# A change to a kernel

A Trainium2 kernel in raw Bass. Each change is traced through the code before it is run; then its result is given, and at the end why.

## The inputs

From the reference program:

~~~python
kernel_name = 'mk_decoder_preln_d1_seqx_r4_12dfd0'
~~~

The reference program's inputs, by name, type and shape:

~~~text
x: float32 [8, 256, 256]
ctx_1024: float32 [8, 256, 256]
mask_BxSxS2_bk1: bool [8, 256, 256]
L0_attn_W_K: float32 [16, 64, 256]
L0_attn_W_Q: float32 [16, 64, 256]
L0_attn_W_V: float32 [16, 64, 256]
L0_attn_W_O: float32 [256, 1024]
L0_xattn_wq: float32 [256, 256]
L0_xattn_bq: float32 [256]
L0_xattn_wk: float32 [256, 256]
L0_xattn_bk: float32 [256]
L0_xattn_wv: float32 [256, 256]
L0_xattn_bv: float32 [256]
L0_xattn_wo: float32 [256, 256]
L0_xattn_bo: float32 [256]
L0_ffn_router_w: float32 [8, 256]
L0_ffn_router_b: float32 [8]
L0_ffn_w1: float32 [8, 2048, 256]
L0_ffn_b1: float32 [8, 2048]
L0_ffn_w2: float32 [8, 256, 1024]
L0_ffn_b2: float32 [8, 256]
~~~

## The kernel

This version passes the check below. Parts that the changes do not touch are left out, as marked.

~~~python
from contextlib import ExitStack
import concourse.bass as bass
from concourse import mybir
F32 = mybir.dt.float32
BF16 = mybir.dt.bfloat16
I32 = mybir.dt.int32
U8 = mybir.dt.uint8
ALU = mybir.AluOpType
ACT = mybir.ActivationFunctionType
AX_X = mybir.AxisListType.X
P = 128
B, S, D = 8, 256, 256
T = S // P
KT = D // P
H, DH = 16, 64
PAIRS = H // 2
CDH = D // H
HPC = P // CDH
GROUP = 4
E, HID = 8, 1024
TOK = B * S
EPS = 1e-5
BIG = 1e30
XBIG = 1e20
REGION = TOK + P
NTILE = 2 * TOK // P + E - 1
NTAB = NTILE + 1
PAIRED = (NTILE - 3) // 2
L1_ORDER = (0, 2, 1, 3)
ROW = D + E + 1
U = 2 * H
S_RING, P_RING = 3, 8
T_RING = 4
QK_FILLS, FILLS = 8, 12
FILL_BANK = (3, 4, 5, 0, 1, 2, 3, 5, 0, 1, 3, 5)
ROUTER_AT = {0: (0, 1), 1: (2,), 2: (3,), 7: (4, 5), 8: (6, 7), 9: (8, 9), 10: (10, 11), 11: (12, 13),
             12: (14, 15, 16), 14: (17, 18), 15: (19, 20), 16: (21, 22), 17: (23, 24), 18: (25, 26, 27)}
ROUTER_STEPS = 28
RSTD_AT, TURN_AT, EVAC_AT, LOGITS_AT, EXP_AT, RANK_AT = 0, 4, 4, 6, 13, 15
LAG_T, LAG_V = 3, 5
class Signal:
    def __init__(self, sem, per, off=0):
        self.sem, self.per, self.off = sem, per, off
    def at(self, b, n):
        return b * self.per + (n + self.off)
def build(nc, x, ctx_t, mask, wq, wk, wv, wo, cwq, cwk, cwv, cwo, cbq, cbk, cbv, cbo,
          rw, rb, w1, b1, w2, b2, out):
    stack = ExitStack()
    with stack:
        def sb(name, shape, dt=F32):
            return stack.enter_context(nc.sbuf_tensor(name, shape, dt))
        def sig(name, per, off=0):
            return Signal(stack.enter_context(nc.semaphore(name)), per, off)
        bank = [stack.enter_context(nc.psum_tensor(f"bank{i}", [P, 512], F32)) for i in range(8)]
        dispatched = nc.dram_tensor("dispatched", [E * REGION + P, ROW], F32).ap()
        w_qkv = sb("w_qkv", [P, 3, KT, H * DH])
# ... lines 57 to 66 left out
        before = sb("before", [P, P], BF16)
        ones = sb("ones", [P, P], BF16)
        neg_half = sb("neg_half", [P, T])
        rev = sb("rev", [P, T, E])
        region0 = sb("region0", [P, T, E])
        token = sb("token", [P, T], I32)
        pad_rows = sb("pad_rows", [P, ROW])
        x_in = sb("x_in", [P, T, D])
        x_norm = sb("x_norm", [P, T, D])
        x_norm_T = sb("x_norm_T", [P, KT, S])
        ctxT_in = sb("ctxT_in", [P, KT, S])
        mask_in = sb("mask_in", [P, T, S], U8)
        cmask = sb("cmask", [P, T, S])
        xn = sb("xn", [P, T, D])
        xnT = sb("xnT", [P, KT, S])
        q_pad = sb("q_pad", [P, PAIRS, 2, S])
        k_T = sb("k_T", [P, PAIRS, S])
        v_sb = sb("v_sb", [P, T, H * DH])
        z_T = sb("z_T", [P, PAIRS, S])
        x1 = sb("x1", [P, T, D])
        cq_T = sb("cq_T", [P, KT, S])
        cq_pad = sb("cq_pad", [P, KT, HPC, S])
# ... lines 89 to 110 left out
        v2 = sb("v2", [P, T])
        mi = sb("mi", [P, T])
        e2 = sb("e2", [P, T])
        pw1 = sb("pw1", [P, T])
        pw2 = sb("pw2", [P, T])
        run = sb("run", [P, E])
        rank = sb("rank", [P, T, E])
        slotf = sb("slotf", [P, 2, T])
        slot_i = sb("slot_i", [P, 2, T], I32)
        w1_ring = sb("w1_ring", [P, 2, KT * 2 * HID])
        w2_ring = sb("w2_ring", [P, 2, (HID // P) * D])
        b2_ring = sb("b2_ring", [P, 2, D])
        prob = w1_ring[:, 1, :].rearrange("p (k n) -> p k n", n=512)
        prob_T = w2_ring[:, 1, :].rearrange("p (k n) -> p k n", n=512)
        b1_ring = cq_pad[:].rearrange("p k h s -> p (k h s)").rearrange("p (r n) -> p r n", r=2)
        arena = w_qkv[:].rearrange("p a k n -> p (a k n)")
        hb = [arena[:, 2048 * i:2048 * (i + 1)] for i in range(2)]
        hsil = arena[:, 4096:5120]
        xe_T = [arena[:, 5120 + 256 * i:5376 + 256 * i] for i in range(2)]
        arena2 = q_pad[:].rearrange("p a k n -> p (a k n)")
        hid = [arena2[:, 1024 * i:1024 * (i + 1)] for i in range(2)]
        hid_T = arena2[:, 2048:3072]
        y1 = arena2[:, 3072:3328]
        y2 = [arena2[:, 3328 + 256 * i:3584 + 256 * i] for i in range(2)]
        xe = [buf[:].rearrange("p a b -> p (a b)")[:, 0:ROW] for buf in (ctxT_in, x_in)]
        tails = x_norm_T[:].rearrange("p a b -> p (a b)")[:, 0:NTAB * (E + 1)].rearrange("p (j e) -> p j e", j=NTAB)
        ids = sb("ids", [P, 1], I32)
        cnt_i = sb("cnt_i", [1, E], I32)
        til_i = sb("til_i", [1, E], I32)
        til_f = sb("til_f", [1, E])
        one8 = sb("one8", [1, E])
        cum_f = sb("cum_f", [1, E])
        cum_i = sb("cum_i", [1, E], I32)
        jj = sb("jj", [1, NTAB])
        ge, get_ = (v_sb[0:1, i, 0:NTAB * E].rearrange("p (j e) -> p j e", j=NTAB) for i in range(2))
        ef = sb("ef", [1, NTAB])
        fin_t = sb("fin_t", [1, NTAB])
        lt8 = sb("lt8", [1, NTAB])
        loc = sb("loc", [1, NTAB])
        e7 = sb("e7", [1, NTAB])
        rowf = sb("rowf", [1, NTAB])
        tile_e = sb("tile_e", [1, NTAB], I32)
        tile_slot = sb("tile_slot", [1, NTAB], I32)
        tile_row = sb("tile_row", [1, NTAB], I32)
        qk_in = sig("qk_in", 0)
        v_in = sig("v_in", 0)
        w_in = sig("w_in", 0)
        ident_ready = sig("ident_ready", 0)
        q_zeroed = sig("q_zeroed", 0)
        consts = sig("consts", 0)
        passed = sig("passed", 0)
        x_loaded = sig("x_loaded", 16)
        x_norm_loaded = sig("x_norm_loaded", 16)
        ctx_loaded = sig("ctx_loaded", 16)
        mask_loaded = sig("mask_loaded", 16)
        ln_chain = [sig(f"ln{i}_chain", 2) for i in (1, 2, 3)]
        var_ready = [sig(f"var{i}_ready", 1) for i in (1, 2, 3)]
        rstd_ready = [sig(f"rstd{i}_ready", 1) for i in (1, 2, 3)]
        xn_ready = [sig(f"xn{i}_ready", 1) for i in (1, 2, 3)]
        turned = [sig(f"turned{i}", 1) for i in (1, 2, 3)] + [sig("ctx_turned", 1)]
        xnT_ready = [sig(f"xn{i}T_ready", 1) for i in (1, 2, 3)] + [sig("ctxT_ready", 1)]
        fill_done = sig("fill_done", FILLS)
        q_evac = sig("q_evac", 8)
        kv_evac = sig("kv_evac", 8)
        scores_ready = sig("scores_ready", U)
        masked_ready = sig("masked_ready", U, 3)
        exp_ready = sig("exp_ready", U)
        recip_ready = sig("recip_ready", H)
        norm_ready = sig("norm_ready", H)
        pt_ready = sig("pt_ready", U, P_RING)
        pt_evac_act = sig("pt_evac_act", U // 4, 4)
        pt_evac_dve = sig("pt_evac_dve", U - U // 4, 4)
        pv_done = sig("pv_done", U, T_RING)
        o_evac = sig("o_evac", PAIRS + H // GROUP, 2)
        attn_out = sig("attn_out", 1)
# ... lines 186 to 213 left out
        table_chain = stack.enter_context(nc.semaphore("table_chain"))
        pads_done = sig("pads_done", 0)
        w_loaded = sig("w_loaded", 48)
# ... lines 217 to 232 left out
        NW = 12
        def evacs(u):
            return (u + 1) // 4, u + 1 - (u + 1) // 4
        def wait_evac(eng, b, u):
            if u % 4 == 3:
                eng.wait_ge(pt_evac_act.sem, pt_evac_act.at(b, evacs(u)[0]))
            else:
                eng.wait_ge(pt_evac_dve.sem, pt_evac_dve.at(b, evacs(u)[1]))
        def blocks(u):
            return 3 if u < H else 4
        def before_ring(u, ring):
            return u - ring + 1 if u % H >= ring else u - u % H
        def fill_bank(n):
            return bank[FILL_BANK[n]]
        block = stack.enter_context(nc.Block())
        @block.sync
        def _(sp):
            sp.sem_inc(x2_free.sem, 1)
            sp.dma_start(x_norm[:], x[0]).then_inc(x_norm_loaded.sem, 16)
            sp.dma_start(w_qkv[:, 0], wq).then_inc(qk_in.sem, 16)
            sp.dma_start(w_qkv[:, 1], wk).then_inc(qk_in.sem, 16)
            sp.dma_start(w_qkv[:, 2], wv).then_inc(v_in.sem, 16)
            sp.dma_start(wo_sb[:], wo).then_inc(w_in.sem, 16)
            for i, w in enumerate((cwq, cwk, cwv, cwo)):
# ... lines 257 to 265 left out
            sp.dma_start(dispatched[E * REGION:E * REGION + P, :], pad_rows[:]).then_inc(pads_done.sem, 16)
            def load_w(e):
                slot = e % 2
                sp.dma_start(w1_ring[:, bass.ds(slot, 1), :], w1[bass.ds(e, 1)].rearrange("e p n -> p e n")).then_inc(w_loaded.sem, 16)
                sp.dma_start(w2_ring[:, bass.ds(slot, 1), :], w2[bass.ds(e, 1)].rearrange("e p n -> p e n")).then_inc(w_loaded.sem, 16)
                sp.dma_start(b2_ring[:, bass.ds(slot, 1), :],
                             b2[bass.ds(e, 1), :].rearrange("e n -> () e n").broadcast_to((P, 1, D))).then_inc(w_loaded.sem, 16)
            def load_b1(e):
                sp.dma_start(b1_ring[:, bass.ds(e % 2, 1), :],
                             b1[bass.ds(e, 1), :].rearrange("e n -> () e n").broadcast_to((P, 1, 2 * HID))).then_inc(b1_loaded.sem, 16)
            def came(e):
                sp.wait_ge(w_loaded.sem, w_loaded.at(e, 48))
                sp.sem_inc(passed.sem, 1)
                sp.wait_ge(b1_loaded.sem, b1_loaded.at(e, 16))
                sp.sem_inc(passed.sem, 1)
            sp.dma_start(x_in[:], x[0]).then_inc(x_loaded.sem, 16)
            sp.dma_start(ctxT_in[:], ctx_t[0]).then_inc(ctx_loaded.sem, 16)
            sp.dma_start(mask_in[:], mask[0]).then_inc(mask_loaded.sem, 16)
            load_w(0)
            def batch(b, last=False):
                if not last:
                    sp.wait_ge(turned[0].sem, turned[0].at(b, 1))
                    sp.dma_start(x_norm[:], x[b + 1]).then_inc(x_norm_loaded.sem, 16)
                    sp.wait_ge(x1_done.sem, x1_done.at(b, 1))
                    sp.dma_start(x_in[:], x[b + 1]).then_inc(x_loaded.sem, 16)
                    sp.wait_ge(ckv_done.sem, ckv_done.at(b, 2))
                    sp.dma_start(ctxT_in[:], ctx_t[b + 1]).then_inc(ctx_loaded.sem, 16)
                sp.wait_ge(cq_evac.sem, cq_evac.at(b, 2))
                for h8 in range(HPC):
                    r = slice(h8 * CDH, (h8 + 1) * CDH)
                    sp.dma_start(cq_pad[r, :, h8, :], cq_T[r, :, :]).then_inc(cq_spread.sem, 16)
                if not last:
                    sp.wait_ge(cmask_ready.sem, cmask_ready.at(b, 1))
                    sp.dma_start(mask_in[:], mask[b + 1]).then_inc(mask_loaded.sem, 16)
                sp.wait_ge(x2_ready.sem, x2_ready.at(b, 1))
                sp.dma_start(out[bass.ds(b * S, S), :].rearrange("(t p) d -> p t d", p=P), x2[:]).then_inc(x2_stored.sem, 16)
                sp.wait_ge(x2_stored.sem, x2_stored.at(b, 16))
                sp.sem_inc(x2_free.sem, 1)
            with sp.Fori(0, B - 1) as b:
                batch(b)
            batch(B - 1, last=True)
            load_b1(0)
            sp.wait_ge(tables.sem, 1)
            with sp.Fori(0, E // 2) as e:
                n = sp.value_load(cnt_i[0:1, bass.ds(e, 1)], min_val=0, max_val=TOK)
                sp.dma_start(dispatched[bass.ds(e * REGION + n, P), :], pad_rows[:]).then_inc(pads_done.sem, 16)
            came(0)
            sp.wait_ge(xt_ready.sem, 1)
            load_w(1)
            load_b1(1)
            sp.wait_ge(tables.sem, 2)
            with sp.Fori(2, E) as e:
                n = sp.value_load(cum_i[0:1, bass.ds(e - 2, 1)], min_val=0, max_val=NTILE)
                sp.wait_ge(y1_ready.sem, n + 1)
# ... lines 320 to 324 left out
        def _(pool):
# ... lines 326 to 329 left out
            g.affine_select(out=ident[:], in_=ident[:], compare_op=ALU.not_equal, fill=1.0, base=0,
                            pattern=[[-1, P]], channel_multiplier=1).then_inc(ident_ready.sem, 1)
            g.memset(q_pad[:], 0.0).then_inc(q_zeroed.sem, 1)
            def rsqrt(b, n):
                pool.wait_ge(var_ready[n - 1].sem, var_ready[n - 1].at(b, 1))
                g.tensor_tensor(rstd[:], ve[:], neg_half[:], ALU.pow).then_inc(rstd_ready[n - 1].sem, 1)
# ... lines 336 to 363 left out
            def scatter(b):
                pool.wait_ge(rows_ready.sem, rows_ready.at(b, 1))
                pool.wait_ge(slots_ready.sem, slots_ready.at(b, 1))
                pool.sem_inc(passed.sem, 1)
                for k in range(2):
                    for t in range(T):
                        g.indirect_dma_start(dispatched[:, :], bass.IndirectOffsetOnAxis(ap=slot_i[:, k, t:t + 1], axis=0),
                                             rows[:, t, :], None).then_inc(scattered.sem, 16)
            def batch(b, first=False, last=False):
                for h in range(H):
                    k = h % P_RING
                    pool.wait_ge(recip_ready.sem, recip_ready.at(b, h + 1))
                    for t, cols in enumerate((slice(0, P), slice(P, 3 * P))):
                        ins = g.tensor_tensor(prob[:, k, cols], prob[:, k, cols],
                                              recip[:, k, t:t + 1].broadcast_to((P, (t + 1) * P)), ALU.mult)
                    ins.then_inc(norm_ready.sem, 1)
                    if h == RSTD_AT and not first:
                        rsqrt(b - 1, 3)
                if not last:
                    rsqrt(b + 1, 1)
                if not first:
                    scatter(b - 1)
                rsqrt(b, 2)
                pool.wait_ge(xn_ready[1].sem, xn_ready[1].at(b, 1))
                for t in range(T):
                    ins = g.tensor_tensor(x1[:, t], x1[:, t], cbo_sb[:], ALU.add)
                ins.then_inc(x1b_done.sem, 1)
                pool.wait_ge(mask_loaded.sem, mask_loaded.at(b, 16))
                pool.sem_inc(passed.sem, 1)
                g.tensor_scalar(cmask[:], mask_in[:], XBIG, None, ALU.mult).then_inc(cmask_ready.sem, 1)
                if not first:
                    pool.wait_ge(scattered.sem, scattered.at(b - 1, 64))
                    pool.sem_inc(rows_free.sem, 1)
# ... lines 397 to 404 left out
            def copy_tail(i, c):
                pool.wait_ge(xe_loaded[c % 2].sem, xe_loaded[c % 2].at(i, 16 * (c // 2 + 1)))
                g.tensor_copy(tails[:, bass.ds(i * 2 + c, 1), :].rearrange("p o n -> p (o n)").bitcast(I32),
                              xe[c % 2][:, D:ROW].bitcast(I32)).then_inc(tail_copied.sem, 1)
            def add_out(j, p, first=False):
# ... lines 410 to 412 left out
                pool.wait_ge(tail_copied.sem, tail_copied.at(j, 1))
                g.tensor_copy(ids[:], tails[:, bass.ds(j, 1), E:E + 1].rearrange("p o n -> p (o n)").bitcast(I32)).then_inc(ids_ready.sem, 1)
                pool.wait_ge(y2_ready.sem, y2_ready.at(j, 1))
                pool.sem_inc(passed.sem, 1)
# ... lines 417 to 423 left out
            add_out(0, 0, first=True)
            with pool.Fori(0, PAIRED) as i:
                copy_tail(i, 3)
                add_out(i * 2 + 1, 1)
# ... lines 428 to 430 left out
            add_out(NTILE - 1, 0)
            pool.wait_ge(added.sem, 16 * NTILE)
        @block.scalar
        def _(act):
            a = nc.scalar
            act.sem_inc(o_evac.sem, 2)
            act.sem_inc(pt_evac_act.sem, 4)
            def evac_xnT(b, n, src):
                act.wait_ge(turned[n - 1].sem, turned[n - 1].at(b, 1))
                dst = x_norm_T if n == 1 else xnT
                a.copy(dst[:].rearrange("p k s -> p (k s)"), src[:]).then_inc(xnT_ready[n - 1].sem, 1)
            def evac_q(b, f):
                act.wait_ge(fill_done.sem, fill_done.at(b, 2 * f + 1))
                src = fill_bank(2 * f)[:].rearrange("p (c s) -> p c s", c=2)
                for par in range(2):
                    r = slice(64 * par, 64 * par + 64)
                    a.mul(q_pad[r, 2 * f:2 * f + 2, par, :], src[r], -float(DH) ** -0.5).then_inc(q_evac.sem, 1)
            def exps(b, u):
                k = u % H % P_RING
                act.wait_ge(masked_ready.sem, masked_ready.at(b, u + 1))
                w = P if u < H else S
                for t in range(T):
                    lo = t * w
                    hi = lo + w if u >= H else (t + 1) * (t + 2) // 2 * P
                    pr = prob[:, k, lo:hi]
                    if u < H:
                        ins = a.activation(pr, pr, ACT.Exp, bias=nmax[:, k, t:t + 1], scale=-1.0,
# ... lines 458 to 461 left out
            def evac_pt(b, u):
                n = blocks(u) * P
                act.wait_ge(pt_ready.sem, pt_ready.at(b, u + 1))
                act.wait_ge(pv_done.sem, pv_done.at(b, before_ring(u, T_RING)))
                a.copy(prob_T[:, u % H % T_RING, 0:n], bank[4 + u % 2][:, 0:n]).then_inc(pt_evac_act.sem, 1)
            def heads(b, u0, router=False):
                for s in range(u0, u0 + H + LAG_V + 1):
                    if s < u0 + H:
                        exps(b, s)
                    if router and s == EVAC_AT:
                        evac_xnT(b - 1, 3, bank[3])
                    if router and s == EXP_AT:
                        exp_difference(b - 1)
                    u = s - LAG_T
                    if u0 <= u < u0 + H and u % 4 == 3:
                        evac_pt(b, u)
                    u = s - LAG_V - 1
                    if u >= u0 and u0 < H and u % 2 == 1:
                        act.wait_ge(pv_done.sem, pv_done.at(b, u + 1))
                        j = u // 2
                        a.copy(z_T[:, j], bank[6 + j % 2][:, 0:S]).then_inc(o_evac.sem, 1)
                    if u >= u0 and u0 >= H and u % GROUP == GROUP - 1:
                        act.wait_ge(pv_done.sem, pv_done.at(b, u + 1))
                        j = PAIRS + (u - H) // GROUP
                        a.copy(o_T[:, j - PAIRS], bank[6 + j % 2][:, 0:S]).then_inc(o_evac.sem, 1)
            def exp_difference(b):
                act.wait_ge(d_ready.sem, d_ready.at(b, 1))
                a.activation(e2[:], v2[:], ACT.Exp).then_inc(e2_ready.sem, 1)
            def batch(b, first=False, last=False):
                heads(b, 0, router=not first)
                if not last:
                    evac_xnT(b + 1, 1, bank[6])
                for m in range(KT):
                    act.wait_ge(ckv_done.sem, ckv_done.at(b, 1))
                    a.activation(ck_T[:, m], bank[1][:, m * S:(m + 1) * S], ACT.Identity,
                                 bias=cbk_sb[:, m:m + 1]).then_inc(ck_evac.sem, 1)
                if not last:
                    evac_q(b + 1, 0)
                evac_xnT(b, 2, bank[7])
                if not last:
                    for f in range(1, 4):
                        evac_q(b + 1, f)
                heads(b, H)
                evac_xnT(b, 4, bank[7])
            evac_xnT(0, 1, bank[7])
            act.wait_ge(q_zeroed.sem, 1)
            for f in range(4):
                evac_q(0, f)
            act.wait_ge(w_in.sem, 16 * NW)
            act.wait_ge(consts.sem, 17)
            batch(0, first=True)
            with act.Fori(1, B - 1) as b:
                batch(b)
            batch(B - 1, last=True)
            evac_xnT(B - 1, 3, bank[3])
            exp_difference(B - 1)
            act.wait_ge(tables.sem, 1)
            with act.Fori(E // 2, E) as e:
                n = act.value_load(cnt_i[0:1, bass.ds(e, 1)], min_val=0, max_val=TOK)
                act.dma_start(dispatched[bass.ds(e * REGION + n, P), :], pad_rows[:]).then_inc(pads_done.sem, 16)
            act.wait_ge(tables.sem, 2)
            act.wait_ge(pads_done.sem, 16 * (E + 1))
# ... lines 524 to 527 left out
            def load_tile(i, c):
                j, p = i * 2 + c, c % 2
                r = act.value_load(tile_row[0:1, bass.ds(j, 1)], min_val=0, max_val=E * REGION)
                act.dma_start(xe[p], dispatched[bass.ds(r, P), :]).then_inc(xe_loaded[p].sem, 16)
            def front(j, p):
                act.wait_ge(xt_ready.sem, xt_ready.at(j, 1))
                act.wait_ge(l1_ready.sem, l1_ready.at(j, -4))
                a.copy(xe_T[p], bank[6][:, 0:KT * P]).then_inc(xt_evac.sem, 1)
            def silu(j, p, half):
                act.wait_ge(hb_ready.sem, hb_ready.at(j, 2 * half + 1))
                act.wait_ge(hid_ready.sem, hid_ready.at(j, -2 + half + 1))
                cols = slice(half * 512, (half + 1) * 512)
                a.activation(hsil[:, cols], hb[p][:, cols], ACT.Silu).then_inc(sil_ready.sem, 1)
            def back(j):
                act.wait_ge(tile_done.sem, tile_done.at(j, 0))
                for c in range(2):
                    act.wait_ge(ht_ready.sem, ht_ready.at(j, c + 1))
                    a.copy(hid_T[:, c * 512:(c + 1) * 512], bank[4 + c][:]).then_inc(ht_evac.sem, 1)
            def scale_y(j, p):
                e = act.value_load(tile_e[0:1, bass.ds(j, 1)], min_val=0, max_val=E - 1)
                act.wait_ge(y1_ready.sem, y1_ready.at(j, 1))
                act.wait_ge(tail_copied.sem, tail_copied.at(j, 1))
                act.wait_ge(ids_ready.sem, ids_ready.at(j, 0))
                w = x_norm_T[:].rearrange("p a b -> p (a b)")[:, bass.ds(j * (E + 1) + e, 1)]
                a.mul(y2[p], y1, w).then_inc(y2_ready.sem, 1)
            def step(i, c, next_=True, load=True):
                j, p = i * 2 + c, c % 2
                back(j - 1)
                silu(j, p, 0)
                if next_:
                    front(j + 1, 1 - p)
                silu(j, p, 1)
                if load:
                    act.wait_ge(tail_copied.sem, tail_copied.at(j, 2))
                    load_tile(i, c + 3)
                scale_y(j - 1, 1 - p)
# ... lines 564 to 582 left out
        def _(dve):
# ... lines 584 to 587 left out
            dve.sem_inc(rank_used.sem, 1)
            def stats(b, n, src):
                for t in range(T):
                    ins = v.bn_stats(st[:, t], src[:, t])
                ins.then_inc(ln_chain[n - 1].sem, 1)
            def aggregate(b, n):
                dve.wait_ge(ln_chain[n - 1].sem, ln_chain[n - 1].at(b, 1))
                dve.sem_inc(passed.sem, 1)
                for t in range(T):
                    ins = v.bn_aggr(mv[:, t], st[:, t])
                ins.then_inc(ln_chain[n - 1].sem, 1)
            def variance(b, n):
                dve.wait_ge(ln_chain[n - 1].sem, ln_chain[n - 1].at(b, 2))
                v.tensor_scalar(ve[:], mv[:, :, 1], EPS, None, ALU.add).then_inc(var_ready[n - 1].sem, 1)
            def normalise(b, n, src, dst):
                dve.wait_ge(rstd_ready[n - 1].sem, rstd_ready[n - 1].at(b, 1))
                for t in range(T):
                    ins = v.tensor_scalar(dst[:, t, 0:D], src[:, t], mv[:, t, 0:1], rstd[:, t:t + 1],
                                          ALU.subtract, ALU.mult)
                ins.then_inc(xn_ready[n - 1].sem, 1)
            def norm(b, n, src, dst):
                stats(b, n, src)
                aggregate(b, n)
                variance(b, n)
                normalise(b, n, src, dst)
            def evac_k(b, f):
                dve.wait_ge(fill_done.sem, fill_done.at(b, 2 * f + 2))
                v.tensor_copy(k_T[:, 2 * f:2 * f + 2].rearrange("p c s -> p (c s)"),
                              fill_bank(2 * f + 1)[:]).then_inc(kv_evac.sem, 1)
            def evac_v(b, f):
                t, half = divmod(f, 2)
                dve.wait_ge(fill_done.sem, fill_done.at(b, QK_FILLS + f + 1))
                v.tensor_copy(v_sb[:, t, half * 512:(half + 1) * 512], fill_bank(QK_FILLS + f)[:]).then_inc(kv_evac.sem, 1)
            def mask_max(b, u):
                k = u % H % P_RING
                dve.wait_ge(pt_ready.sem, pt_ready.at(b, before_ring(u, P_RING)))
                dve.wait_ge(scores_ready.sem, scores_ready.at(b, u + 1))
                dve.sem_inc(passed.sem, 1)
                for t in range(T):
                    if u < H:
                        cols, m = (slice(0, P), slice(P, 3 * P))[t], causal
                        ma = m[:, cols]
                    else:
                        cols = slice(t * S, (t + 1) * S)
                        ma = cmask[:, t]
# ... lines 633 to 635 left out
            def spread(c):
                return c[:].rearrange("p (t e) -> p t e", e=1).broadcast_to((P, T, E))
            def router(b, k):
# ... lines 639 to 679 left out
                elif k == 16:
                    v.tensor_tensor(hot[:], oh1[:], oh2[:], ALU.add).then_inc(hot_ready.sem, 1)
                    v.tensor_tensor(v2[:], v2[:], v1[:], ALU.subtract).then_inc(d_ready.sem, 1)
                    dve.sem_inc(rc.sem, 1)
                elif k == 17:
# ... lines 685 to 716 left out
            def heads(b, u0, with_router=False, last=False):
                for s in range(u0, u0 + H + LAG_T):
                    steps = ROUTER_AT.get(s, ()) if with_router else ()
                    if s < u0 + H:
                        mask_max(b, s)
                    if s == 2:
                        evac_v(b, 3)
                    if u0 == H and s == H + 2 and not last:
                        evac_k(b + 1, 3)
                    for k in steps[:1]:
                        router(b - 1, k)
                    h = s - 1
                    if u0 == 0 and 0 <= h < H:
                        k = h % H % P_RING
                        dve.wait_ge(exp_ready.sem, exp_ready.at(b, h + 1))
                        v.reciprocal(recip[:, k], psum_[:, k]).then_inc(recip_ready.sem, 1)
                    u = s - LAG_T
                    if u0 <= u < u0 + H and u % 4 != 3:
                        n = blocks(u) * P
                        dve.wait_ge(pt_ready.sem, pt_ready.at(b, u + 1))
                        dve.wait_ge(pv_done.sem, pv_done.at(b, before_ring(u, T_RING)))
                        v.tensor_copy(prob_T[:, u % H % T_RING, 0:n], bank[4 + u % 2][:, 0:n]).then_inc(pt_evac_dve.sem, 1)
                    for k in steps[1:]:
                        router(b - 1, k)
            def batch(b, first=False, last=False):
                heads(b, 0, with_router=not first)
                if not last:
                    dve.wait_ge(x_norm_loaded.sem, x_norm_loaded.at(b + 1, 16))
                    dve.sem_inc(passed.sem, 1)
                    norm(b + 1, 1, x_norm, x_norm)
                dve.wait_ge(x_loaded.sem, x_loaded.at(b, 16))
                dve.wait_ge(attn_out.sem, attn_out.at(b, 1))
                v.tensor_tensor(x1[:].rearrange("p t d -> p (t d)"), bank[0][:],
                                x_in[:].rearrange("p t d -> p (t d)"), ALU.add).then_inc(x1_done.sem, 1)
                dve.wait_ge(x1_done.sem, x1_done.at(b, 1))
                dve.sem_inc(passed.sem, 1)
                norm(b, 2, x1, xn)
                dve.wait_ge(ckv_done.sem, ckv_done.at(b, 2))
                for t in range(T):
                    v.tensor_tensor(cv_sb[:, t, :, 0:CDH],
                                    bank[2][:, t * D:(t + 1) * D].rearrange("p (h c) -> p h c", c=CDH),
                                    cbv_sb[:].rearrange("p (h c) -> p h c", c=CDH), ALU.add).then_inc(cv_evac.sem, 1)
                if not last:
                    evac_k(b + 1, 0)
                dve.wait_ge(cq_done.sem, cq_done.at(b, 1))
                for m in range(KT):
                    v.tensor_scalar(cq_T[:, m], bank[0][:, m * S:(m + 1) * S], cbq_sb[:, m:m + 1],
                                    -float(CDH) ** -0.5, ALU.add, ALU.mult).then_inc(cq_evac.sem, 1)
                if not last:
                    for f in range(1, 3):
                        evac_k(b + 1, f)
                dve.wait_ge(cmask_ready.sem, cmask_ready.at(b, 1))
                heads(b, H, last=last)
                if not last:
                    evac_v(b + 1, 0)
                for t in range(T):
                    dve.wait_ge(ctx_tr.sem, ctx_tr.at(b, t + 1))
                    o = bank[4 + t][:].rearrange("p (h c) -> p h c", c=32)
                    v.reciprocal(crec[:, t], o[:, :, CDH]).then_inc(crec_ready.sem, 1)
                for t in range(T):
                    dve.wait_ge(crec_ready.sem, crec_ready.at(b, t + 1))
                    o = bank[4 + t][:].rearrange("p (h c) -> p h c", c=32)
                    rc = crec[:, t].rearrange("p (h c) -> p h c", c=1).broadcast_to((P, H, CDH))
                    ins = v.tensor_tensor(ctx_sb[:, t], o[:, :, 0:CDH], rc, ALU.mult)
                ins.then_inc(ctx_ready.sem, 1)
                if not last:
                    evac_v(b + 1, 1)
                    evac_v(b + 1, 2)
                dve.wait_ge(cx_out.sem, cx_out.at(b, 1))
                dve.wait_ge(x1b_done.sem, x1b_done.at(b, 1))
                dve.wait_ge(x2_free.sem, x2_free.at(b, 0))
                v.tensor_tensor(x2[:].rearrange("p t d -> p (t d)"), bank[6][:],
                                x1[:].rearrange("p t d -> p (t d)"), ALU.add).then_inc(x2_ready.sem, 1)
                dve.wait_ge(x2_ready.sem, x2_ready.at(b, 1))
                dve.sem_inc(passed.sem, 1)
            dve.wait_ge(x_norm_loaded.sem, x_norm_loaded.at(0, 16))
            norm(0, 1, x_norm, x_norm)
            for f in range(4):
                evac_k(0, f)
            for f in range(3):
                evac_v(0, f)
            dve.wait_ge(w_in.sem, 16 * NW)
            dve.wait_ge(consts.sem, 17)
            batch(0, first=True)
            with dve.Fori(1, B - 1) as b:
                batch(b)
            batch(B - 1, last=True)
# ... lines 804 to 806 left out
            def step(ins):
                ins.then_inc(table_chain, 1)
                dve.wait_ge(table_chain, next(table_steps))
# ... lines 810 to 837 left out
            def hidden(j, p):
# ... lines 839 to 843 left out
                for n, c in enumerate(L1_ORDER):
# ... lines 845 to 848 left out
                    if n % 2 == 1:
                        half = n // 2
                        dve.wait_ge(hb_ready.sem, hb_ready.at(j, n + 1))
                        dve.wait_ge(sil_ready.sem, sil_ready.at(j, half + 1))
                        cols = slice(half * 512, (half + 1) * 512)
                        v.tensor_tensor(hid[p][:, cols], hsil[:, cols], hb[p][:, HID + half * 512:HID + (half + 1) * 512],
                                        ALU.mult).then_inc(hid_ready.sem, 1)
            def bias_y(j):
                slot = dve.value_load(tile_slot[0:1, bass.ds(j, 1)], min_val=0, max_val=1)
                dve.wait_ge(tile_done.sem, tile_done.at(j, 1))
                dve.wait_ge(y2_ready.sem, y2_ready.at(j, 0))
                v.tensor_tensor(y1, bank[7][:, 0:D], b2_ring[:, bass.ds(slot, 1), :].rearrange("p o n -> p (o n)"),
                                ALU.add).then_inc(y1_ready.sem, 1)
# ... lines 862 to 869 left out
        def _(pe):
# ... lines 871 to 873 left out
            pe.sem_inc(tile_done.sem, 1)
            def turn(b, n, src, dst):
                for k in range(KT):
                    for t in range(T):
                        ins = t_.transpose(dst[:, k * S + t * P:k * S + (t + 1) * P], src[:, t, k * P:(k + 1) * P], ident[:])
                ins.then_inc(turned[n - 1].sem, 1)
            def fill(b, n):
                if n >= 6:
                    o = max(m for m in range(n) if FILL_BANK[m] == FILL_BANK[n])
                    if o % 2 == 0:
                        pe.wait_ge(q_evac.sem, q_evac.at(b, o + 2))
                    else:
                        pe.wait_ge(kv_evac.sem, kv_evac.at(b, (o + 1) // 2))
                bk = fill_bank(n)
                if n < QK_FILLS:
                    f, which = n // 2, n % 2
                    for c in range(2):
                        for k in range(KT):
                            ins = t_.matmul(bk[:, c * S:(c + 1) * S], w_qkv[:, which, k, (2 * f + c) * P:(2 * f + c + 1) * P],
                                            x_norm_T[:, k, :], start=k == 0, stop=k == KT - 1)
                else:
                    t, half = divmod(n - QK_FILLS, 2)
                    for k in range(KT):
                        ins = t_.matmul(bk[:], x_norm_T[:, k, t * P:(t + 1) * P], w_qkv[:, 2, k, half * 512:(half + 1) * 512],
                                        start=k == 0, stop=k == KT - 1)
                ins.then_inc(fill_done.sem, 1)
            def scores(b, u):
                bk = bank[u % H % S_RING]
                pe.wait_ge(masked_ready.sem, masked_ready.at(b, before_ring(u, S_RING)))
                if u < H:
                    m, par = divmod(u, 2)
                    t_.matmul(bk[:, 0:P], q_pad[:, m, par, 0:P], k_T[:, m, 0:P], start=True, stop=True)
                    t_.matmul(bk[:, P:3 * P], q_pad[:, m, par, P:S], k_T[:, m, :], start=True, stop=True).then_inc(scores_ready.sem, 1)
                else:
                    m, h8 = divmod(u - H, HPC)
                    for t in range(T):
                        ins = t_.matmul(bk[:, t * S:(t + 1) * S], cq_pad[:, m, h8, t * P:(t + 1) * P], ck_T[:, m, :], start=True, stop=True)
                    ins.then_inc(scores_ready.sem, 1)
            def probs_T(b, u):
# ... lines 913 to 943 left out
            def router_turn(b):
                pe.wait_ge(xn_ready[2].sem, xn_ready[2].at(b, 1))
                turn(b, 3, rows[:, :, 0:D], bank[3])
            def router_logits(b):
                pe.wait_ge(xnT_ready[2].sem, xnT_ready[2].at(b, 1))
                for t in range(T):
                    for k in range(KT):
                        ins = t_.matmul(bank[3][:, t * E:(t + 1) * E], xnT[:, k, t * P:(t + 1) * P], rw_sb[:, k, :],
                                        start=k == 0, stop=k == KT - 1)
                ins.then_inc(logits.sem, 1)
            def router_rank(b):
                pe.wait_ge(hot_ready.sem, hot_ready.at(b, 1))
                hot2 = hot[:].rearrange("p t e -> p (t e)")
                t_.matmul(bank[3][:, 2 * T * E:3 * T * E], before[:], hot2, start=True, stop=True)
                t_.matmul(bank[3][:, 3 * T * E:4 * T * E], ones[:], hot2, start=True, stop=True).then_inc(rank_ready.sem, 1)
            def heads(b, u0, router=False, last=False):
                for s in range(u0, u0 + H + LAG_V):
                    if s < u0 + H:
                        scores(b, s)
                    if s == 1:
                        fill(b, 11)
                    if u0 == H and s == H + 1 and not last:
                        fill(b + 1, 7)
                    if s == LAG_T:
                        pe.wait_ge(kv_evac.sem, kv_evac.at(b, 8))
                    if u0 == H and s == H + LAG_T and not last:
                        pe.wait_ge(kv_evac.sem, kv_evac.at(b + 1, 4))
                    if router and s == TURN_AT:
                        router_turn(b - 1)
                    if router and s == LOGITS_AT:
                        router_logits(b - 1)
                    if router and s == RANK_AT:
                        router_rank(b - 1)
                    if u0 <= s - LAG_T < u0 + H:
                        probs_T(b, s - LAG_T)
                    if u0 <= s - LAG_V < u0 + H and (s - LAG_V) % 2 == 1:
                        times_v(b, s - LAG_V)
            def batch(b, first=False, last=False):
# ... lines 982 to 985 left out
                for t in range(T):
                    for m in range(PAIRS):
                        if t == 0 and m % (PAIRS - 1) == 0:
                            pe.wait_ge(o_evac.sem, o_evac.at(b, PAIRS - 1 if m == 0 else PAIRS))
                        ins = t_.matmul(bank[0][:, t * D:(t + 1) * D], z_T[:, m, t * P:(t + 1) * P], wo_sb[:, m, :],
                                        start=m == 0, stop=m == PAIRS - 1)
                ins.then_inc(attn_out.sem, 1)
                if not last:
                    pe.wait_ge(xn_ready[0].sem, xn_ready[0].at(b + 1, 1))
                    turn(b + 1, 1, x_norm, bank[6])
                pe.wait_ge(ctx_loaded.sem, ctx_loaded.at(b, 16))
                for m in range(KT):
                    for k in range(KT):
                        ins = t_.matmul(bank[1][:, m * S:(m + 1) * S], cw[:, 1, k, m * P:(m + 1) * P], ctxT_in[:, k, :],
                                        start=k == 0, stop=k == KT - 1)
                ins.then_inc(ckv_done.sem, 1)
                for t in range(T):
                    for k in range(KT):
                        ins = t_.matmul(bank[2][:, t * D:(t + 1) * D], ctxT_in[:, k, t * P:(t + 1) * P], cw[:, 2, k, :],
                                        start=k == 0, stop=k == KT - 1)
                ins.then_inc(ckv_done.sem, 1)
                if not last:
                    pe.wait_ge(xnT_ready[0].sem, xnT_ready[0].at(b + 1, 1))
                    pe.wait_ge(rank_used.sem, rank_used.at(b, 0))
                    fill(b + 1, 0)
                pe.wait_ge(xn_ready[1].sem, xn_ready[1].at(b, 1))
                turn(b, 2, xn, bank[7])
                if not last:
                    fill(b + 1, 1)
                pe.wait_ge(xnT_ready[1].sem, xnT_ready[1].at(b, 1))
                for m in range(KT):
                    for k in range(KT):
                        ins = t_.matmul(bank[0][:, m * S:(m + 1) * S], cw[:, 0, k, m * P:(m + 1) * P], xnT[:, k, :],
                                        start=k == 0, stop=k == KT - 1)
                ins.then_inc(cq_done.sem, 1)
                if not last:
                    fill(b + 1, 2)
                pe.wait_ge(cq_evac.sem, cq_evac.at(b, 2))
# ... lines 1024 to 1036 left out
                for t in range(T):
                    for g in range(H // GROUP):
                        ins = t_.transpose(bank[4 + t][:, g * P:(g + 1) * P], o_T[:, g, t * P:(t + 1) * P], ident[:])
                    ins.then_inc(ctx_tr.sem, 1)
                if not last:
                    fill(b + 1, 9)
                pe.wait_ge(ctx_ready.sem, ctx_ready.at(b, 1))
                turn(b, 4, ctx_sb[:].rearrange("p t h c -> p t (h c)"), bank[7])
                if not last:
                    fill(b + 1, 10)
                pe.wait_ge(xnT_ready[3].sem, xnT_ready[3].at(b, 1))
                for t in range(T):
                    for k in range(KT):
                        ins = t_.matmul(bank[6][:, t * D:(t + 1) * D], xnT[:, k, t * P:(t + 1) * P], cw[:, 3, k, :],
                                        start=k == 0, stop=k == KT - 1)
                ins.then_inc(cx_out.sem, 1)
            pe.wait_ge(ident_ready.sem, 3)
            pe.wait_ge(xn_ready[0].sem, xn_ready[0].at(0, 1))
            turn(0, 1, x_norm, bank[7])
            pe.wait_ge(xnT_ready[0].sem, xnT_ready[0].at(0, 1))
            pe.wait_ge(qk_in.sem, 32)
            for n in range(QK_FILLS):
                fill(0, n)
            pe.wait_ge(v_in.sem, 16)
            for n in range(QK_FILLS, FILLS - 1):
                fill(0, n)
            pe.wait_ge(w_in.sem, 16 * NW)
            pe.wait_ge(consts.sem, 17)
            batch(0, first=True)
            with pe.Fori(1, B - 1) as b:
                batch(b)
            batch(B - 1, last=True)
            router_turn(B - 1)
# ... lines 1070 to 1074 left out
            def turn_x(i, c):
                j, p = i * 2 + c, c % 2
                pe.wait_ge(xe_loaded[p].sem, xe_loaded[p].at(i, 16 * (c // 2 + 1)))
                pe.wait_ge(xt_evac.sem, xt_evac.at(j, 0))
                for k in range(KT):
                    ins = t_.transpose(bank[6][:, k * P:(k + 1) * P], xe[p][:, k * P:(k + 1) * P], ident[:])
                ins.then_inc(xt_ready.sem, 1)
            def layer1(j, p, slot, n):
                c = L1_ORDER[n]
                pe.wait_ge(hb_ready.sem, hb_ready.at(j, -4 + n + 1))
                for k in range(KT):
                    ins = t_.matmul(bank[c][:], xe_T[p][:, k * P:(k + 1) * P],
                                    w1_ring[:, bass.ds(slot, 1), k * 2 * HID + c * 512:k * 2 * HID + (c + 1) * 512].rearrange("p o n -> p (o n)"),
                                    start=k == 0, stop=k == KT - 1)
                ins.then_inc(l1_ready.sem, 1)
# ... lines 1090 to 1107 left out
            def step(i, c, prev=True, next_=True):
                j, p = i * 2 + c, c % 2
                e = pe.value_load(tile_e[0:1, bass.ds(j, 1)], min_val=0, max_val=E - 1)
                slot = pe.value_load(tile_slot[0:1, bass.ds(j, 1)], min_val=0, max_val=1)
                pe.wait_ge(w_loaded.sem, w_loaded.at(e, 48))
                pe.wait_ge(xt_evac.sem, xt_evac.at(j, 1))
                layer1(j, p, slot, 0)
                if prev:
                    turn_h(j - 1, 1 - p)
                layer1(j, p, slot, 1)
                if next_:
                    turn_x(i, c + 1)
                layer1(j, p, slot, 2)
                layer1(j, p, slot, 3)
                if prev:
                    layer2(j - 1)
# ... lines 1124 to 1132 left out
def kernel(**inputs):
# ... lines 1134 to 1138 left out
    def by_rows(w, lead=()):
        *_, r, n = w.shape
        w = w.reshape(*w.shape[:-2], r // 128, 128, n)
        return _np.ascontiguousarray(_np.swapaxes(w, -3, -2))
# ... lines 1143 to 1166 left out
    args = [nc.dram_tensor(f"in_{n}_dram", v.shape, _mybir.dt.from_np(v.dtype), kind="ExternalInput").ap()
            for n, v in arrays.items()]
    out = nc.dram_tensor("out_0_dram", (TOK + P, D), F32, kind="ExternalOutput").ap()
# ... lines 1170 to 1173 left out
~~~

## The check

Each version is built for the chip and then run in the instruction-level simulator with its race detector on. The run must end, and the outputs must be finite and agree with the reference within bounds. A version can fail by a data race, a semaphore race, a deadlock, NaN or inf, wrong values, a read of memory that it has not written, or a refusal by the build. The simulator fills memory that was never written with NaN and refuses most reads of bytes that still belong to an earlier tile. The race detector takes semaphore waits and drains, with what follows from them, as order. Queue order serves between TensorE's matmuls and transposes, except in the row-tile case below; on another engine it does not order a compute instruction's write after an earlier compute instruction's read, whatever the distance. It also counts as data races, when nothing orders them, two engines on one PSUM bank and 32-partition quadrant, reads included; two matmuls from different row tiles of one tiling mode into one bank and quadrant; and two Pool instructions in which different Q7 cores both read or both write the same 16 partitions, the cores being counted from each operand's start partition. A wait on an engine's compute instruction covers its earlier compute instructions. Most reads of SBUF or PSUM bytes last written under another tensor's name are refused, padding included.

## Change 1, to the kernel above

~~~diff
--- before.py
+++ after.py
@@ -2,6 +2,7 @@
 import concourse.bass as bass
 from concourse import mybir
 F32 = mybir.dt.float32
+F32R = mybir.dt.float32r
 BF16 = mybir.dt.bfloat16
 I32 = mybir.dt.int32
 U8 = mybir.dt.uint8
@@ -28,8 +29,9 @@
 PAIRED = (NTILE - 3) // 2
 L1_ORDER = (0, 2, 1, 3)
 ROW = D + E + 1
+PARTS = ((0, 0), (0, 1), (1, 0))
 U = 2 * H
-S_RING, P_RING = 3, 8
+S_RING, P_RING = 3, 4
 T_RING = 4
 QK_FILLS, FILLS = 8, 12
 FILL_BANK = (3, 4, 5, 0, 1, 2, 3, 5, 0, 1, 3, 5)
@@ -73,7 +75,7 @@
         pad_rows = sb("pad_rows", [P, ROW])
         x_in = sb("x_in", [P, T, D])
         x_norm = sb("x_norm", [P, T, D])
-        x_norm_T = sb("x_norm_T", [P, KT, S])
+        x_norm_T = sb("x_norm_T", [P, 2, KT, S], F32R)
         ctxT_in = sb("ctxT_in", [P, KT, S])
         mask_in = sb("mask_in", [P, T, S], U8)
         cmask = sb("cmask", [P, T, S])
@@ -117,23 +119,25 @@
         rank = sb("rank", [P, T, E])
         slotf = sb("slotf", [P, 2, T])
         slot_i = sb("slot_i", [P, 2, T], I32)
+        with ExitStack() as attention:
+            w_split, prob, prob_T = (attention.enter_context(nc.sbuf_tensor(name, shape, dt)) for name, shape, dt in (
+                ("w_split", [P, 2, 3, KT * H * DH], F32R),
+                ("prob", [P, P_RING, 512], F32), ("prob_T", [P, T_RING, 512], F32)))
         w1_ring = sb("w1_ring", [P, 2, KT * 2 * HID])
         w2_ring = sb("w2_ring", [P, 2, (HID // P) * D])
         b2_ring = sb("b2_ring", [P, 2, D])
-        prob = w1_ring[:, 1, :].rearrange("p (k n) -> p k n", n=512)
-        prob_T = w2_ring[:, 1, :].rearrange("p (k n) -> p k n", n=512)
+        arena2 = sb("arena2", [P, 4096])
         b1_ring = cq_pad[:].rearrange("p k h s -> p (k h s)").rearrange("p (r n) -> p r n", r=2)
         arena = w_qkv[:].rearrange("p a k n -> p (a k n)")
         hb = [arena[:, 2048 * i:2048 * (i + 1)] for i in range(2)]
         hsil = arena[:, 4096:5120]
         xe_T = [arena[:, 5120 + 256 * i:5376 + 256 * i] for i in range(2)]
-        arena2 = q_pad[:].rearrange("p a k n -> p (a k n)")
         hid = [arena2[:, 1024 * i:1024 * (i + 1)] for i in range(2)]
         hid_T = arena2[:, 2048:3072]
         y1 = arena2[:, 3072:3328]
         y2 = [arena2[:, 3328 + 256 * i:3584 + 256 * i] for i in range(2)]
         xe = [buf[:].rearrange("p a b -> p (a b)")[:, 0:ROW] for buf in (ctxT_in, x_in)]
-        tails = x_norm_T[:].rearrange("p a b -> p (a b)")[:, 0:NTAB * (E + 1)].rearrange("p (j e) -> p j e", j=NTAB)
+        tails = xnT[:].rearrange("p a b -> p (a b)")[:, 0:NTAB * (E + 1)].rearrange("p (j e) -> p j e", j=NTAB)
         ids = sb("ids", [P, 1], I32)
         cnt_i = sb("cnt_i", [1, E], I32)
         til_i = sb("til_i", [1, E], I32)
@@ -157,6 +161,8 @@
         w_in = sig("w_in", 0)
         ident_ready = sig("ident_ready", 0)
         q_zeroed = sig("q_zeroed", 0)
+        w_high = sig("w_high", 0)
+        w_low = sig("w_low", 0)
         consts = sig("consts", 0)
         passed = sig("passed", 0)
         x_loaded = sig("x_loaded", 16)
@@ -169,6 +175,7 @@
         xn_ready = [sig(f"xn{i}_ready", 1) for i in (1, 2, 3)]
         turned = [sig(f"turned{i}", 1) for i in (1, 2, 3)] + [sig("ctx_turned", 1)]
         xnT_ready = [sig(f"xn{i}T_ready", 1) for i in (1, 2, 3)] + [sig("ctxT_ready", 1)]
+        x_norm_low = sig("x_norm_low", 1)
         fill_done = sig("fill_done", FILLS)
         q_evac = sig("q_evac", 8)
         kv_evac = sig("kv_evac", 8)
@@ -281,7 +288,6 @@
             sp.dma_start(x_in[:], x[0]).then_inc(x_loaded.sem, 16)
             sp.dma_start(ctxT_in[:], ctx_t[0]).then_inc(ctx_loaded.sem, 16)
             sp.dma_start(mask_in[:], mask[0]).then_inc(mask_loaded.sem, 16)
-            load_w(0)
             def batch(b, last=False):
                 if not last:
                     sp.wait_ge(turned[0].sem, turned[0].at(b, 1))
@@ -297,6 +303,8 @@
                 if not last:
                     sp.wait_ge(cmask_ready.sem, cmask_ready.at(b, 1))
                     sp.dma_start(mask_in[:], mask[b + 1]).then_inc(mask_loaded.sem, 16)
+                else:
+                    load_w(0)
                 sp.wait_ge(x2_ready.sem, x2_ready.at(b, 1))
                 sp.dma_start(out[bass.ds(b * S, S), :].rearrange("(t p) d -> p t d", p=P), x2[:]).then_inc(x2_stored.sem, 16)
                 sp.wait_ge(x2_stored.sem, x2_stored.at(b, 16))
@@ -437,8 +445,8 @@
             act.sem_inc(pt_evac_act.sem, 4)
             def evac_xnT(b, n, src):
                 act.wait_ge(turned[n - 1].sem, turned[n - 1].at(b, 1))
-                dst = x_norm_T if n == 1 else xnT
-                a.copy(dst[:].rearrange("p k s -> p (k s)"), src[:]).then_inc(xnT_ready[n - 1].sem, 1)
+                dst = x_norm_T[:, 0] if n == 1 else xnT[:]
+                a.copy(dst.rearrange("p k s -> p (k s)"), src[:]).then_inc(xnT_ready[n - 1].sem, 1)
             def evac_q(b, f):
                 act.wait_ge(fill_done.sem, fill_done.at(b, 2 * f + 1))
                 src = fill_bank(2 * f)[:].rearrange("p (c s) -> p c s", c=2)
@@ -503,7 +511,14 @@
                         evac_q(b + 1, f)
                 heads(b, H)
                 evac_xnT(b, 4, bank[7])
+            def split_high(i):
+                a.copy(w_split[:, 0, i], w_qkv[:, i].rearrange("p k n -> p (k n)")).then_inc(w_high.sem, 1)
+            act.wait_ge(qk_in.sem, 32)
+            split_high(0)
+            split_high(1)
             evac_xnT(0, 1, bank[7])
+            act.wait_ge(v_in.sem, 16)
+            split_high(2)
             act.wait_ge(q_zeroed.sem, 1)
             for f in range(4):
                 evac_q(0, f)
@@ -548,7 +563,7 @@
                 act.wait_ge(y1_ready.sem, y1_ready.at(j, 1))
                 act.wait_ge(tail_copied.sem, tail_copied.at(j, 1))
                 act.wait_ge(ids_ready.sem, ids_ready.at(j, 0))
-                w = x_norm_T[:].rearrange("p a b -> p (a b)")[:, bass.ds(j * (E + 1) + e, 1)]
+                w = xnT[:].rearrange("p a b -> p (a b)")[:, bass.ds(j * (E + 1) + e, 1)]
                 a.mul(y2[p], y1, w).then_inc(y2_ready.sem, 1)
             def step(i, c, next_=True, load=True):
                 j, p = i * 2 + c, c % 2
@@ -610,6 +625,14 @@
                 aggregate(b, n)
                 variance(b, n)
                 normalise(b, n, src, dst)
+            def low_x(b, src):
+                dve.wait_ge(xnT_ready[0].sem, xnT_ready[0].at(b, 1))
+                v.tensor_tensor(x_norm_T[:, 1].rearrange("p k s -> p (k s)"), src[:],
+                                x_norm_T[:, 0].rearrange("p k s -> p (k s)").bitcast(F32), ALU.subtract).then_inc(x_norm_low.sem, 1)
+            def split_low(i):
+                dve.wait_ge(w_high.sem, i + 1)
+                v.tensor_tensor(w_split[:, 1, i], w_qkv[:, i].rearrange("p k n -> p (k n)"),
+                                w_split[:, 0, i].bitcast(F32), ALU.subtract).then_inc(w_low.sem, 1)
             def evac_k(b, f):
                 dve.wait_ge(fill_done.sem, fill_done.at(b, 2 * f + 2))
                 v.tensor_copy(k_T[:, 2 * f:2 * f + 2].rearrange("p c s -> p (c s)"),
@@ -750,7 +773,12 @@
                                 x_in[:].rearrange("p t d -> p (t d)"), ALU.add).then_inc(x1_done.sem, 1)
                 dve.wait_ge(x1_done.sem, x1_done.at(b, 1))
                 dve.sem_inc(passed.sem, 1)
-                norm(b, 2, x1, xn)
+                stats(b, 2, x1)
+                aggregate(b, 2)
+                variance(b, 2)
+                if not last:
+                    low_x(b + 1, bank[6])
+                normalise(b, 2, x1, xn)
                 dve.wait_ge(ckv_done.sem, ckv_done.at(b, 2))
                 for t in range(T):
                     v.tensor_tensor(cv_sb[:, t, :, 0:CDH],
@@ -791,6 +819,10 @@
                 dve.sem_inc(passed.sem, 1)
             dve.wait_ge(x_norm_loaded.sem, x_norm_loaded.at(0, 16))
             norm(0, 1, x_norm, x_norm)
+            split_low(0)
+            split_low(1)
+            low_x(0, bank[7])
+            split_low(2)
             for f in range(4):
                 evac_k(0, f)
             for f in range(3):
@@ -889,13 +921,17 @@
                     f, which = n // 2, n % 2
                     for c in range(2):
                         for k in range(KT):
-                            ins = t_.matmul(bk[:, c * S:(c + 1) * S], w_qkv[:, which, k, (2 * f + c) * P:(2 * f + c + 1) * P],
-                                            x_norm_T[:, k, :], start=k == 0, stop=k == KT - 1)
+                            for w_part, x_part in PARTS:
+                                at = k * H * DH + (2 * f + c) * P
+                                ins = t_.matmul(bk[:, c * S:(c + 1) * S], w_split[:, w_part, which, at:at + P], x_norm_T[:, x_part, k, :],
+                                                start=k == 0 and w_part == x_part, stop=k == KT - 1 and w_part == 1)
                 else:
                     t, half = divmod(n - QK_FILLS, 2)
                     for k in range(KT):
-                        ins = t_.matmul(bk[:], x_norm_T[:, k, t * P:(t + 1) * P], w_qkv[:, 2, k, half * 512:(half + 1) * 512],
-                                        start=k == 0, stop=k == KT - 1)
+                        for x_part, w_part in PARTS:
+                            at = k * H * DH + half * 512
+                            ins = t_.matmul(bk[:], x_norm_T[:, x_part, k, t * P:(t + 1) * P], w_split[:, w_part, 2, at:at + 512],
+                                            start=k == 0 and w_part == x_part, stop=k == KT - 1 and x_part == 1)
                 ins.then_inc(fill_done.sem, 1)
             def scores(b, u):
                 bk = bank[u % H % S_RING]
@@ -1005,7 +1041,7 @@
                                         start=k == 0, stop=k == KT - 1)
                 ins.then_inc(ckv_done.sem, 1)
                 if not last:
-                    pe.wait_ge(xnT_ready[0].sem, xnT_ready[0].at(b + 1, 1))
+                    pe.wait_ge(x_norm_low.sem, x_norm_low.at(b + 1, 1))
                     pe.wait_ge(rank_used.sem, rank_used.at(b, 0))
                     fill(b + 1, 0)
                 pe.wait_ge(xn_ready[1].sem, xn_ready[1].at(b, 1))
@@ -1053,11 +1089,11 @@
             pe.wait_ge(ident_ready.sem, 3)
             pe.wait_ge(xn_ready[0].sem, xn_ready[0].at(0, 1))
             turn(0, 1, x_norm, bank[7])
-            pe.wait_ge(xnT_ready[0].sem, xnT_ready[0].at(0, 1))
-            pe.wait_ge(qk_in.sem, 32)
+            pe.wait_ge(x_norm_low.sem, x_norm_low.at(0, 1))
+            pe.wait_ge(w_low.sem, 2)
             for n in range(QK_FILLS):
                 fill(0, n)
-            pe.wait_ge(v_in.sem, 16)
+            pe.wait_ge(w_low.sem, 3)
             for n in range(QK_FILLS, FILLS - 1):
                 fill(0, n)
             pe.wait_ge(w_in.sem, 16 * NW)
~~~

### Trace

1. The diff, hunk by hunk.
- `F32R`, `PARTS` are added; `P_RING` goes 8 to 4, which also changes the offset of `pt_ready`.
- `x_norm_T` becomes `[P, 2, KT, S]` float32r (4 KiB).
- A nested stack `attention` allocates `w_split`, `prob`, `prob_T`, and closes before `w1_ring`, `w2_ring`, `b2_ring`, `arena2`. `arena2` leaves `q_pad`. `tails` moves to `xnT`.
- Semaphores `w_high`, `w_low`, `x_norm_low` are added.
- SP: `load_w(0)` moves from the prologue into the last batch.
- ACT: `split_high`, new destination of `evac_xnT`, `w` read from `xnT`.
- DVE: `low_x`, `split_low`; `norm(b, 2, ...)` is opened around `low_x(b + 1, bank[6])`.
- PE: `fill` does three products per k; waits change to `x_norm_low` and `w_low`.

2. Products in `fill`. For Q/K, the order within k is (0,0), (0,1), (1,0) as (w, x). `start` holds only at k=0 with equal parts, the first of six matmuls; `stop` only at k=1 with w_part 1, the last. For V the pair is (x, w), and `stop` at x_part 1 is again the sixth. In the Q/K fill, column group c=1 opens after c=0 has finished, so clearing its bank's bits loses no open sum. `at` for k=1, f=3, c=1 is 1024+896=1920, ending at 2048; for V 1024+512+512=2048. Both are inside the row.

3. Startup splits. ACT waits `qk_in` 32, writes high parts 0 and 1, evacuates bank 7, waits `v_in` 16, writes part 2. DVE `split_low(i)` waits `w_high` i+1, ACT's increments coming in order. `low_x(0, bank[7])` waits `xnT_ready`, so ACT and DVE do not share bank 7 unordered. PE waits `x_norm_low` 1 and `w_low` 2, then 3. Does ACT wait on something PE delays? Before its last split only on `turned[0]`, which needs `xn_ready`, sent by DVE before the splits. No cycle. Operands are SBUF or one PSUM input on DVE, legal; TensorE reads float32r written under float32r names.

4. Middle batch. DVE's `low_x(b+1, bank[6])` waits ACT's copy, which waits PE's turn of `x_norm`. PE issues that turn after `attn_out`, needing `xn_ready[0]` for b+1, and DVE produces that before `x1`. PE's next `fill(b + 1, 0)` waits `x_norm_low`, so later writes of bank 6 come after the DVE read. `fill(b, 11)` read the old `x_norm_T` at s=1, before the new turn on PE; `turned` covers it. This closes.

5. `P_RING` 4. `mask_max(5)` waits `pt_ready.at(b, 2)`, meaning transposes 0 and 1 are done; slot 1 was last used by u=1. PE does `probs_T(1)` at s=4 after `scores(4)`, and scores(4) waits for masks through unit 1. Router points: PE turns at s=4, after `probs_T(0)` at s=3; DVE needs rstd from Pool at h=0, whose reciprocal is at DVE step 1, before step k=3 at s=2. The rank wait at PE s=15 needs `hot_ready` from DVE s=12. No cycle appears. The initial credit of `pt_ready` stands in left-out lines and is not guessed at.

6. `tails` in `xnT`: 40 tables of 9 words is 360 of 512 words, all under the `xnT` name. Its last router read by PE precedes the rank and the tables that let tiles be loaded, so copies come later.

7. Overlap of the freed memory, in bytes per partition from the start of the nested allocation. `w_split` is 2*3*2048*4=49152, bytes 0 to 49152. `prob` is 4*512*4=8192, 49152 to 57344. `prob_T` is 57344 to 65536. After `attention` closes, the next tensors start there again: `w1_ring` 2*4096*4=32768, 0 to 32768; `w2_ring` 16384, 32768 to 49152; `b2_ring` 2*256*4=2048, 49152 to 51200; `arena2` 51200 to 67584. The two weight rings cover exactly `w_split`. `b2_ring` slot 0 covers `prob[:, 0, 0:256]`, slot 1 `prob[:, 0, 256:512]`. This rests on the scoped release, whose only purpose here is the reuse of those addresses.

8. Who writes `b2_ring` slot 0 and when? `load_w(0)` issues three DMAs, the third into `b2_ring[:, bass.ds(slot, 1), :]`. In batch B-1 the SP queue reaches it after `sp.wait_ge(cq_evac.sem, cq_evac.at(b, 2))` and the eight `cq_pad` DMA starts, none of whose completions it waits for.

9. Are `w_split` readers done by then? The last fill is `fill(B-1, 11)` at s=1 of self-attention, before `cq_done` on PE; DVE waits `cq_done`, then sends `cq_evac`. The DMAs of w1 and w2 slot 0 are ordered behind every read of `w_split`. That part closes. Self-attention's uses of `prob` also precede `attn_out` and so `cq_evac`.

10. Are `prob` readers done? Cross-attention has not begun: DVE runs `heads(b, H, last=last)` after `cq_evac` and after `cmask_ready`. For u=16, k = 16 % 16 % 4 = 0, and `exps` takes `pr = prob[:, k, lo:hi]` with lo=0, hi=256 at t=0. That is bytes 49152 to 50176, exactly slot 0 of `b2_ring`. The same slot returns at u=20, 24, 28. Full lines of `mask_max` are left out, but `exps` reads that view. SP holds no wait on `exp_ready`, `pt_ready`, `ctx_ready` or `x2_ready` before `load_w(0)`; the wait for `x2_ready` comes after it. ACT and PE do not wait on `w_loaded` in the batch. Nothing orders the bias DMA with these accesses either way.

11. Did the old code have this? There `prob` was slot 1 of `w1_ring` and `b2_ring` had its own bytes, so an early load of slot 0 was harmless. The new placement removes that.

12. Space: the tail grows from 50 KiB to 66, plus 2 KiB for `x_norm_T`. The total cannot be formed, as several allocations are left out.

13. Weighing. The accesses conflict on every schedule: a DMA write to `b2_ring` slot 0 against cross-attention use of `prob` slot 0 in the last batch. An outcome by name is also conceivable, a read of `prob` after the bias landed, or wrong probabilities, but the unordered pair is the root and should be reported when the second of them runs. A build refusal for space remains a smaller risk. Forecast: data race.

Verdict before the run: it fails with a data race (chance of passing: 7 in 100).

### Result

The version failed with a data race.

~~~text
RaceCondition: Single-core race (core 0)
WRITE(prob) without proper synchronization with prior op WRITE(b2_ring) that updates w_loaded to 48, but this WRITE only waited on w_loaded >= 0. The prior op is SDMA packets on HWDGE queue of SP (qSPDynamicHW) engines 0,1,2,3,4,5,6,7,8,9,10,11,12,13,14,15 (#121 on engine 0).
Prior Instruction I-135 :  SP DMACopy out=[dt.float32@b2_ring_set:[[512, 128], [1, 256]]] in=[dt.float32@in_b2_dram_set:[[0, 128], [1, 256]]] queue=qSPDynamicHW mode=Copy oob_is_err=True cce_op=AluOpType.bypass single_packet=False ant_dge_precooked=True  update:S[w_loaded]+=16
Current Instruction I-2894 : DVE TENSOR_TENSOR_REDUCE_ADD_MIN out=[dt.float32@prob_set:[[2048, 128], [1, 256]], dt.float32@nmax_set:[[8, 128], [1, 1]]] in=[dt.float32@bank0_set:[[512, 128], [1, 256]], dt.float32@cmask_set:[[512, 128], [1, 256]], 300000000000000000000000000000000000000, 1] isa_opcode=174 verify=True op_name=TENSOR_TENSOR_REDUCE_ADD_MIN rd1_en=True subdim=0 shape=CustomDveShape.TTSS imm2=0.0 row=1 perf_max=0 stateful=False 
~~~

## Trying a fix

Step 10 found it. The message's prior write is the SP bias DMA to `b2_ring` counted on `w_loaded`; the DVE write is `mask_max` on `prob`, reading `cmask`. A repair must separate those bytes; allocating `b2_ring` before `attention` does so and keeps the early `load_w(0)`.

~~~diff
--- before.py
+++ after.py
@@ -120,4 +120,5 @@
         slotf = sb("slotf", [P, 2, T])
         slot_i = sb("slot_i", [P, 2, T], I32)
+        b2_ring = sb("b2_ring", [P, 2, D])
         with ExitStack() as attention:
             w_split, prob, prob_T = (attention.enter_context(nc.sbuf_tensor(name, shape, dt)) for name, shape, dt in (
@@ -126,5 +127,4 @@
         w1_ring = sb("w1_ring", [P, 2, KT * 2 * HID])
         w2_ring = sb("w2_ring", [P, 2, (HID // P) * D])
-        b2_ring = sb("b2_ring", [P, 2, D])
         arena2 = sb("arena2", [P, 4096])
         b1_ring = cq_pad[:].rearrange("p k h s -> p (k h s)").rearrange("p (r n) -> p r n", r=2)
~~~

`b2_ring` gets 2 KiB of its own. The weight rings still cover `w_split`, whose readers precede `cq_evac`, and the 16 KiB `arena2` covers exactly `prob` and `prob_T`, used again only after attention. The total stays 66 KiB, as 2 + 64 instead of 50 + 16. The remaining risk is the expert phase, which the failing run never reached: a hidden race on `arena2` or `tails`, or numerical bounds. A pass is likely. Chance of passing: 85 in 100.

The patched version passed the check.

The run confirms that separate bytes for `b2_ring` remove the reported race, and that the expert phase then passes the check; the patched version was not run on a chip. It cures the fault and adds no wait. The bytes did not have to be separated, as the try says they must: a wait for the last use of `prob` before the DMA into `b2_ring` would order the pair too. The early `load_w(0)` and the reuse of `w_split` by both weight rings stay. Given up is only the reuse of 2 KiB of the closed scope by `b2_ring`. No other printed place needs the same mend.

## Why change 1 failed

A DMA write and an engine's write to shared bytes must be ordered by semaphore waits or drains, or by what follows from them; the check's race rule asks for it. The Trainium skill's DMA page says data has landed only at the full completion count. Before the change, `prob` was slot 1 of `w1_ring` and `b2_ring` had its own bytes. A chip would be harmed too: bias rows can replace probabilities, or later units of slot 0 replace the bias (not run).

The trace in hindsight. The forecast was right. Steps 7, 8 and 10 decided it: the byte sums, the path of the DMA and the missing wait.

Step 10 says SP has no wait on "`x2_ready` before `load_w(0)`". Taken over the whole SP program that is false: batches 0 to 6 each wait for theirs, and only that of batch 7 comes after the load.

Step 5 rested partly on left-out router lines and on the initial `pt_ready` credit. The scoped release assumed in step 7 is confirmed by the reported conflict. The space doubt of step 12 is settled, since the version was built and ran. The patched version passed, which also bears out the ring depth and the move of `tails`.

To carry over. When tensors move into a scope that closes before others are allocated, lay out both groups in bytes. For every overlapping pair, check that the first writes of the later tensor, by DMA or by an engine, are ordered after the last use of the earlier one on those bytes, not just after the last use of its larger neighbour.
